# A change to a kernel

A Trainium2 kernel in Tile for eight cores. Each change is traced through the code before it is run; then its result is given, and at the end why.

## The inputs

From the reference program:

~~~python
kernel_name = 'mk_adj_resnorm_d1_adj_r2_e8f7cf'
~~~

The reference program's inputs, by name, type and shape, before any split over the cores:

~~~text
x: bfloat16 [32, 256, 384]
adj: bfloat16 [32, 256, 256]
L0_gnn_wq: bfloat16 [384, 384]
L0_gnn_bq: bfloat16 [384]
L0_gnn_wk: bfloat16 [384, 384]
L0_gnn_bk: bfloat16 [384]
L0_gnn_wv: bfloat16 [384, 384]
L0_gnn_bv: bfloat16 [384]
L0_gnn_wo: bfloat16 [384, 384]
L0_gnn_bo: bfloat16 [384]
L0_gnn_w1: bfloat16 [384, 1536]
L0_gnn_b1: bfloat16 [1536]
L0_gnn_w2: bfloat16 [1536, 384]
L0_gnn_b2: bfloat16 [384]
L0_gnn_alpha1: bfloat16 [384]
L0_gnn_gamma1: bfloat16 [384]
L0_gnn_alpha2: bfloat16 [384]
L0_gnn_gamma2: bfloat16 [384]
~~~

## The kernel

This version passes the check below.

~~~python
import concourse.bass as bass
from concourse import mybir
from concourse.libnrt import PhysicalAddress, get_fabric, logical_to_physical_core_id
BF = mybir.dt.bfloat16
F32 = mybir.dt.float32
ACT = mybir.ActivationFunctionType
ALU = mybir.AluOpType
NB, T, D, H, DH, F = 4, 256, 384, 8, 48, 1536
TOK = NB * T
SCALE = DH ** -0.5
def input_shard_spec():
    c = ("core_a", "core_b", "hbm")
    return {"x": (c, None, None), "adj": (c, None, None)}
def kernel(tc, ins, outs):
    nc = tc.nc
    out = outs[0]
    g = {k[7:]: v for k, v in ins.items() if k.startswith("L0_gnn_")}
    x, adj = ins["x"], ins["adj"]
    xf = x[:, :, :].rearrange("b t d -> (b t) d")
    with (
        tc.sbuf_pool(name="const", bufs=1) as cp,
        tc.sbuf_pool(name="work", bufs=2) as wp,
        tc.psum_pool(name="psA", bufs=2) as psA,
        tc.psum_pool(name="psB", bufs=2) as psB,
        tc.psum_pool(name="psT", bufs=2) as psT,
    ):
        xt = cp.tile([128, 8, D], BF, name="xt")
        wqk = wp.tile([128, 2, 3, D], BF, name="wqk", tag="pT")
        wq, wk = wqk[:, 0], wqk[:, 1]
        wv = cp.tile([128, 3, D], BF, name="wv")
        wo = cp.tile([128, 3, D], BF, name="wo")
        w1 = cp.tile([128, 3, F], BF, name="w1")
        w2 = cp.tile([128, 12, D], BF, name="w2")
        ad = wp.tile([128, NB, 2, T], BF, name="ad", tag="pT")
        R = cp.tile([8, 128], BF, name="R")
        R2 = cp.tile([18, 128], BF, name="R2")
        warm = cp.tile([128, 512], BF, name="warm")
        eps = cp.tile([128, 2], F32, name="eps")
        ident = cp.tile([128, 128], BF, name="ident")
        ones = cp.tile([128, 128], BF, name="ones")
        wqp = cp.tile([128, 3, H, 64], BF, name="wqp")
        wkp = cp.tile([128, 3, H, 64], BF, name="wkp")
        va = cp.tile([128, 8, H, 50], BF, name="va")
        mhalf = cp.tile([128, 2], F32, name="mhalf")
        kw = {k: g[k][:, :].rearrange("(c p) f -> p c f", p=128) for k in ("wq", "wk", "wv", "wo", "w1", "w2")}
        xk = xf.rearrange("(n p) d -> p n d", p=128)
        nc.vector.memset(warm[:], 0.0)
        nc.vector.memset(R[:], 0.0)
        nc.gpsimd.memset(ones[:], 1.0)
        nc.sync.dma_start(out=xt[:, 0:4], in_=xk[:, 0:4])
        nc.scalar.dma_start(out=wq, in_=kw["wq"])
        nc.sync.dma_start(out=wk, in_=kw["wk"])
        nc.gpsimd.affine_select(out=ident[:], in_=ones[:], compare_op=ALU.is_equal, fill=0.0,
                                base=0, pattern=[[-1, 128]], channel_multiplier=1)
        for i, v_ in enumerate(("bq", "bk")):
            nc.scalar.dma_start(out=R[4 * i:4 * i + 4, :].rearrange("q (j e) -> q j e", j=2)[:, :, 0:DH],
                                in_=g[v_][:].rearrange("(q j d) -> q j d", q=4, j=2))
        for (v_, a, n) in (("bv", 8, 3), ("gamma1", 11, 3), ("b1", 14, 12)):
            nc.gpsimd.dma_start(out=R2[a - 8:a - 8 + n, :], in_=g[v_][:].rearrange("(n p) -> n p", p=128))
        nc.sync.dma_start(out=wv[:], in_=kw["wv"])
        nc.sync.dma_start(out=ad[:, 0:2], in_=adj[0:2, :, :].rearrange("b (n p) k -> p b n k", p=128))
        nc.sync.dma_start(out=xt[:, 4:8], in_=xk[:, 4:8])
        nc.sync.dma_start(out=ad[:, 2:4], in_=adj[2:4, :, :].rearrange("b (n p) k -> p b n k", p=128))
        nc.sync.dma_start(out=wo[:], in_=kw["wo"])
        rows = {}
        def load_row(v_):
            t_ = cp.tile([128, D], BF, name="r_" + v_)
            nc.sync.dma_start(out=t_[:], in_=g[v_][:].unsqueeze(0).broadcast_to([128, D]))
            rows[v_] = t_
        for v_ in ("bo", "alpha1", "gamma1", "b2"):
            load_row(v_)
        nc.sync.dma_start(out=w1[:], in_=kw["w1"])
        for v_ in ("alpha2", "gamma2"):
            load_row(v_)
        nc.sync.dma_start(out=w2[:], in_=kw["w2"])
        nc.vector.memset(wqp[:, :, :, DH:64], 0.0)
        nc.vector.memset(wkp[:, :, :, DH:64], 0.0)
        nc.vector.memset(va[:, :, :, DH:DH + 1], 1.0)
        nc.vector.memset(mhalf[:], -0.5)
        nc.vector.memset(eps[:, 0:1], 1e-6)
        nc.vector.memset(eps[:, 1:2], 1e-5)
        nc.vector.tensor_copy(wqp[:, :, :, 0:DH], wq.rearrange("p c (h e) -> p c h e", h=H))
        nc.vector.tensor_copy(wkp[:, :, :, 0:DH], wk.rearrange("p c (h e) -> p c h e", h=H))
        cols = cp.tile([128, 8], F32, name="cols")
        cols2 = cp.tile([128, 18], F32, name="cols2")
        bqs = cp.tile([128, 4], F32, name="bqs")
        bvb = cp.tile([128, 3, 128], BF, name="bvb")
        def warm_up(k):
            pw = psA.tile([128, 2, 512], F32, name="s")
            for i in range(k):
                nc.tensor.matmul(pw[:, i % 2, :], warm[:, 0:128], warm[:], start=True, stop=True)
        def columns1():
            ptr = psT.tile([128, 8], BF, name="tp")
            nc.tensor.transpose(ptr[:], R[:], ident[0:8, 0:8])
            nc.vector.tensor_copy(cols[:], ptr[:])
            nc.vector.tensor_scalar(bqs[:], cols[:, 0:4], SCALE, None, ALU.mult)
        def columns2():
            ptr = psT.tile([128, 18], BF, name="tp")
            nc.tensor.transpose(ptr[:], R2[:], ident[0:18, 0:18])
            nc.vector.tensor_copy(cols2[:], ptr[:])
            nc.vector.tensor_copy(bvb[:], ptr[:, 0:3].unsqueeze(2).broadcast_to([128, 3, 128]))
        qT = [cp.tile([128, 4, 512], BF, name=f"qT{i}") for i in range(2)]
        kT = [cp.tile([128, 4, 512], BF, name=f"kT{i}") for i in range(2)]
        ea = [cp.tile([128, 2, T], BF, name=f"ea{b}") for b in range(NB)]
        sums = cp.tile([128, 8, H], F32, name="sums")
        xT = [cp.tile([128, 3, 512], BF, name=f"xT{i}") for i in range(2)]
        x1T = [cp.tile([128, 3, 512], BF, name=f"x1T{i}") for i in range(2)]
        x1b = [cp.tile([128, D], BF, name=f"x1b{i}") for i in range(8)]
        xb = [cp.tile([128, D], BF, name=f"xb{i}") for i in range(8)]
        xg = [cp.tile([128, D], BF, name=f"xg{i}") for i in range(8)]
        every = cp.tile([128, 56, D], BF, name="every")
        mine = cp.tile([128, 8, D], BF, name="mine")
        rbo = cp.tile([128, D], BF, name="rbo")
        g1b = cp.tile([128, D], BF, name="g1b")
        def rstd(ssq, n, scale, eps):
            v_ = wp.tile([128, n], F32, name="rv")
            nc.gpsimd.tensor_scalar(v_[:], ssq, scale, eps, ALU.mult, ALU.add)
            r_ = wp.tile([128, n], F32, name="rr")
            nc.gpsimd.tensor_tensor(r_[:], v_[:], mhalf[:, 0:n], ALU.pow)
            return r_
        def rstd_act(ssq, scale, which):
            v_ = wp.tile([128, 1], F32, name="rv")
            nc.scalar.activation(v_[:], ssq, ACT.Sqrt, bias=eps[:, which:which + 1], scale=scale)
            r_ = wp.tile([128, 1], F32, name="rr")
            nc.vector.reciprocal(r_[:], v_[:])
            return r_
        def x_transpose(n):
            pt = psT.tile([128, 3, 128], BF, name="tp")
            for c in range(3):
                nc.tensor.transpose(pt[:, c, :], xt[:, n, c * 128:(c + 1) * 128], ident[:])
            dst = xT[n // 4][:, :, (n % 4) * 128:(n % 4 + 1) * 128]
            if n % 2:
                nc.scalar.copy(dst, pt[:])
            else:
                nc.vector.tensor_copy(dst, pt[:])
        def adj_transpose(b):
            pa = psT.tile([128, 2, 2, 128], BF, name="tp")
            for kt in range(2):
                for qt in range(2):
                    nc.tensor.transpose(pa[:, kt, qt, :], ad[:, b, qt, kt * 128:(kt + 1) * 128], ident[:])
            nc.scalar.activation(ea[b][:], pa[:].rearrange("p k n t -> p k (n t)"), ACT.Exp)
        def qk(hf, pr, evacuate=True):
            ps = psA.tile([128, 2, 512], F32, name="s")
            for i, w_ in enumerate((wqp, wkp)):
                for c in range(3):
                    nc.tensor.matmul(ps[:, i, :], w_[:, c, 2 * pr:2 * pr + 2, :].rearrange("p h e -> p (h e)"),
                                     xT[hf][:, c, :], start=(c == 0), stop=(c == 2))
            if evacuate:
                qk_evacuate(hf, pr, ps)
            return ps
        def qk_evacuate(hf, pr, ps):
            nc.scalar.activation(qT[hf][:, pr], ps[:, 0, :], ACT.Identity, bias=bqs[:, pr:pr + 1], scale=SCALE)
            nc.vector.tensor_scalar(kT[hf][:, pr], ps[:, 1, :], cols[:, 4 + pr:5 + pr], None, ALU.add)
        def vproj(n):
            ps = psB.tile([128, D], F32, name="mm")
            for c in range(3):
                nc.tensor.matmul(ps[:], xT[n // 4][:, c, (n % 4) * 128:(n % 4 + 1) * 128], wv[:, c, :],
                                 start=(c == 0), stop=(c == 2))
            nc.vector.tensor_copy(va[:, n, :, 0:DH], ps[:].rearrange("p (h e) -> p h e", h=H))
        pTs = {}
        def scores(b, pr):
            o = b % 2 * T
            if pr == 0:
                pTs[b] = wp.tile([128, H, 2, T], BF, name="pT", tag="pT")
            ps = psA.tile([128, 2, 512], F32, name="s")
            for kt in range(2):
                for j in range(2):
                    nc.tensor.matmul(ps[:, j, kt * 256:(kt + 1) * 256],
                                     kT[b // 2][64 * j:64 * j + 64, pr, o + kt * 128:o + kt * 128 + 128],
                                     qT[b // 2][64 * j:64 * j + 64, pr, o:o + T], start=True, stop=True)
            e_ = wp.tile([128, 2, 512], BF, name="e_")
            nc.scalar.activation(e_[:], ps[:], ACT.Exp)
            nc.vector.tensor_tensor(pTs[b][:, 2 * pr:2 * pr + 2].rearrange("p j k t -> p j (k t)"), e_[:],
                                    ea[b][:].rearrange("p k t -> p (k t)").unsqueeze(1).broadcast_to([128, 2, 512]),
                                    ALU.mult)
        ctxs, xns = {}, {}
        def pv(n):
            b, qt = n // 2, n % 2
            pc = psB.tile([128, H, 49], F32, name="mm")
            for h in range(H):
                for kt in range(2):
                    nc.tensor.matmul(pc[:, h, :], pTs[b][:, h, kt, qt * 128:(qt + 1) * 128],
                                     va[:, 2 * b + kt, h, 0:49], start=(kt == 0), stop=(kt == 1))
            nc.vector.tensor_copy(sums[:, n, :], pc[:, :, 48])
            rs = wp.tile([128, H], F32, name="rs")
            nc.vector.reciprocal(rs[:], sums[:, n, :])
            ctxs[n] = wp.tile([128, H, DH], BF, name="ctx")
            nc.vector.tensor_tensor(ctxs[n][:], pc[:, :, 0:DH], rs[:].unsqueeze(2).broadcast_to([128, H, DH]), ALU.mult)
        def ctx_transpose(n):
            pt = psT.tile([128, 3, 128], BF, name="tp")
            c2 = ctxs[n][:].rearrange("p h e -> p (h e)")
            for c in range(3):
                nc.tensor.transpose(pt[:, c, :], c2[:, c * 128:(c + 1) * 128], ident[:])
            ctxs[n] = wp.tile([128, 3, 128], BF, name="ctxT")
            nc.scalar.copy(ctxs[n][:], pt[:])
        def wo_norm(n):
            po = psB.tile([128, D], F32, name="mm")
            for c in range(3):
                nc.tensor.matmul(po[:], ctxs[n][:, c, :], wo[:, c, :], start=(c == 0), stop=(c == 2))
            y = wp.tile([128, D], BF, name="y")
            nc.vector.tensor_tensor(y[:], po[:], xb[n][:], ALU.add)
            sq = wp.tile([128, D], BF, name="sq")
            ssq = wp.tile([128, 1], F32, name="ssq")
            nc.scalar.activation(sq[:], y[:], ACT.Square, accum_out=ssq[:])
            r_ = rstd(ssq[:], 1, 1.0 / D, 1e-6)
            xns[n] = wp.tile([128, D], BF, name="xn")
            nc.vector.scalar_tensor_tensor(xns[n][:], y[:], r_[:], rows["alpha1"][:], ALU.mult, ALU.mult)
            nc.gpsimd.tensor_tensor(x1b[n][:], xns[n][:], g1b[:], ALU.add)
        def x1_transpose(n):
            pt = psT.tile([128, 3, 128], BF, name="tp")
            for c in range(3):
                nc.tensor.transpose(pt[:, c, :], xns[n][:, c * 128:(c + 1) * 128], ident[:])
            nc.vector.tensor_tensor(x1T[n // 4][:, :, (n % 4) * 128:(n % 4 + 1) * 128], pt[:],
                                    cols2[:, 3:6].unsqueeze(2).broadcast_to([128, 3, 128]), ALU.add)
        hTs = {}
        def ff1(gr, part):
            w = 256 if gr else 512
            k = 1024 // w
            if part == 0:
                hTs[gr] = wp.tile([128, 12, w], BF, name="hT", tag="hT")
            src = x1T[1][:, :, (gr - 1) * 256:gr * 256] if gr else x1T[0][:]
            ps = psA.tile([128, k, w], F32, name="s")
            for j in range(k):
                m = k * part + j
                for c in range(3):
                    nc.tensor.matmul(ps[:, j, :], w1[:, c, m * 128:(m + 1) * 128], src[:, c],
                                     start=(c == 0), stop=(c == 2))
                nc.scalar.activation(hTs[gr][:, m, :], ps[:, j, :], ACT.Silu, bias=cols2[:, 6 + m:7 + m])
        def residual_g(n):
            nc.gpsimd.tensor_tensor(xg[n][:], xt[:, n], rows["gamma2"][:], ALU.add)
        def ff2(n):
            residual_g(n)
            gr, i = (n // 2 - 1, n % 2) if n > 3 else (0, n)
            pz = psB.tile([128, D], F32, name="mm")
            for m in range(12):
                nc.tensor.matmul(pz[:], hTs[gr][:, m, i * 128:(i + 1) * 128], w2[:, m, :], start=(m == 0), stop=(m == 11))
            y2 = wp.tile([128, D], BF, name="y2")
            nc.vector.tensor_tensor(y2[:], pz[:], x1b[n][:], ALU.add)
            sq = wp.tile([128, D], BF, name="sq")
            ssq = wp.tile([128, 1], F32, name="ssq")
            nc.scalar.activation(sq[:], y2[:], ACT.Square, accum_out=ssq[:])
            r_ = rstd_act(ssq[:], 1.0 / D, 0) if n > 5 else rstd(ssq[:], 1, 1.0 / D, 1e-6)
            v1 = wp.tile([128, D], BF, name="v1")
            nc.vector.tensor_tensor(v1[:], y2[:], rows["alpha2"][:], ALU.mult)
            v = wp.tile([128, D], BF, name="v")
            nc.vector.scalar_tensor_tensor(v[:], v1[:], r_[:], xg[n][:], ALU.mult, ALU.add)
            st = wp.tile([128, 6], F32, name="st")
            nc.vector.bn_stats(st[:], v[:])
            mv = wp.tile([128, 2], F32, name="mv")
            nc.vector.bn_aggr(mv[:], st[:])
            r2 = rstd_act(mv[:, 1:2], 1.0, 1) if n > 5 else rstd(mv[:, 1:2], 1, 1.0, 1e-5)
            nc.vector.tensor_scalar(mine[:, n, :], v[:], mv[:, 0:1], r2[:], ALU.subtract, ALU.mult)
        def row_const():
            pr_ = psB.tile([128, D], F32, name="mm")
            for c in range(3):
                nc.tensor.matmul(pr_[:], bvb[:, c, :], wo[:, c, :], start=(c == 0), stop=(c == 2))
            nc.vector.tensor_tensor(rbo[:], pr_[:], rows["bo"][:], ALU.add)
            nc.gpsimd.tensor_tensor(g1b[:], rows["gamma1"][:], rows["b2"][:], ALU.add)
        def residual_b(n):
            nc.gpsimd.tensor_tensor(xb[n][:], xt[:, n], rbo[:], ALU.add)
        steps = """
        WU12 XT0 XT1 XT2 XT3 QC AT0 QK01 S00 QK02 S01 AT1 QK03 S02 VP0 S03 VP1 S10 VP2 S11 VP3 S12 AT2 AT3 S13
        RC RB0 RB1 XT4 XT5 PV0 XT6 PV1 XT7 QK10 CT0 CT1 RB2 RB3 QK11 WO0 WO1 PV2 QK12 PV3 XN0 QK13 XN1 CT2 CT3 VP4 WO2
        VP5 WO3 VP6 VP7 XN2 XN3 FA00 FA01 FA02 FA03 FA04 FA05 RB4 RB5
        S20 S21 FB0 S22 S23 S30 FB1 PV4 S31 PV5 S32 CT4 FB2 CT5 S33 WO4 PV6 WO5 PV7 FB3 CT6 CT7 RB6 RB7 XN4 XN5 WO6 WO7
        FA10 FA11 XN6 FA12 XN7 FB4 FB5 FA20 FA21 FA22 FB6 FB7
        """.split()
        def qk_first():
            ps = qk(0, 0, False)
            columns1()
            columns2()
            qk_evacuate(0, 0, ps)
        call = dict(QC=qk_first, WU=warm_up, XT=x_transpose, AT=adj_transpose, QK=qk, S=scores, VP=vproj, PV=pv, CT=ctx_transpose, WO=wo_norm,
                    XN=x1_transpose, FA=ff1, FB=ff2, RC=row_const, RB=residual_b, RG=residual_g)
        def run(names):
            for st_ in names:
                k = st_.rstrip("0123456789")
                arg = st_[len(k):]
                call[k](*([int(arg)] if k == "WU" else (int(c) for c in arg)))
        ov = out[:, :, :].rearrange("(r b) (t p) d -> r p (b t) d", b=NB, p=128)
        fabric = get_fabric()
        pieces = ((0, 2), (2, 4), (4, 5), (5, 6), (6, 7), (7, 8))
        def exchange(cc, which):
            for arm in tc.SwitchCoreId([mybir.EngineType.Pool, mybir.EngineType.SP]):
                rank = arm.logical % 8
                first = arm.logical - rank
                def address(r):
                    return PhysicalAddress.from_phys(logical_to_physical_core_id(first + r, arm.node_id_4),
                                                     node_id=arm.node_id_4)
                def mask(r):
                    me, to = address(r), address(0)
                    return fabric.reachable_engines(me.rid, int(me.se_id), to.rid, int(to.se_id))
                for gi in which:
                    lo, hi = pieces[gi]
                    w = hi - lo
                    if rank:
                        to = address(0)
                        cc.remote_dma(every[:, lo * 7 + (rank - 1) * w: lo * 7 + rank * w, :], mine[:, lo:hi, :],
                                      remote_sem=cc.sems[gi], pid=to.pnc, routing_id=to.rid, dma_engine_mask=mask(rank))
                    else:
                        nc.sync.dma_start(out=ov[0, :, lo:hi], in_=mine[:, lo:hi, :])
                        if gi == 0:
                            cc.wait_entry_barrier(synchronizes=[every[:]])
                        cc.wait_inc(cc.sems[gi], sum(bin(mask(r)).count("1") for r in range(1, 8)), acquire=[every[:]])
                        got = every[:, lo * 7:hi * 7].rearrange("p (r t) d -> p r t d", t=w)
                        for t in range(w):
                            nc.sync.dma_start(out=ov[1:8, :, lo + t].rearrange("r p d -> p r d"), in_=got[:, :, t])
        cut1 = steps.index("XN4")
        with tc.collective(replica_groups=[list(range(8))], shared_outs=[every[:]], sems=len(pieces)) as cc:
            run(steps[:cut1])
            exchange(cc, [0, 1])
            run(steps[cut1:])
            exchange(cc, [2, 3, 4, 5])
~~~

## The check

Each version is built for the chip and then run in the instruction-level simulator with its race detector on. The run must end, and the outputs must be finite and agree with the reference within bounds. A version can fail by a data race, a semaphore race, a deadlock, NaN or inf, wrong values, a read of memory that it has not written, or a refusal by the build. The simulator fills memory that was never written with NaN and refuses most reads of bytes that still belong to an earlier tile. Tile gives a tile its slot at its first write; tiles of one tag take their slots in the order in which the code first writes them, while other ready work may be reordered; a deadlock over slots is found when the kernel is built.

## Change 1, to the kernel above

~~~diff
--- before.py
+++ after.py
@@ -1,4 +1,3 @@
-import concourse.bass as bass
 from concourse import mybir
 from concourse.libnrt import PhysicalAddress, get_fabric, logical_to_physical_core_id
 BF = mybir.dt.bfloat16
@@ -8,6 +7,122 @@
 NB, T, D, H, DH, F = 4, 256, 384, 8, 48, 1536
 TOK = NB * T
 SCALE = DH ** -0.5
+ORDERED = {mybir.EngineType.PE, mybir.EngineType.Activation, mybir.EngineType.DVE, mybir.EngineType.Pool}
+class Op:
+    pass
+class Schedule:
+    def __init__(self):
+        self.ops, self.spec, self.tiles, self.arrival, self.order = [], {}, {}, {}, []
+    def op(self, eng, dur, fn, reads, writes, uses=(), table=None, boost=0):
+        o = Op()
+        o.eng, o.dur, o.fn, o.reads, o.writes, o.table, o.boost = eng, dur, fn, list(reads), list(writes), table, boost
+        o.temps = [k for k in dict.fromkeys([*reads, *writes, *uses])]
+        self.ops.append(o)
+    def arrange(self, tables):
+        ops = self.ops
+        writers, users = {}, {}
+        for i, o in enumerate(ops):
+            o.i = i
+            o.temps = [k for k in o.temps if k in self.spec]
+            for k in o.temps:
+                users.setdefault(k, []).append(i)
+            for k in o.writes:
+                writers.setdefault(k, []).append(i)
+        for o in ops:
+            o.pre = {w for k in o.reads for w in writers.get(k, ()) if w != o.i}
+            o.ready0 = max([self.arrival.get(k, 0) for k in o.reads] + [0])
+        for a, b in zip(tables, tables[1:]):
+            last = [o.i for o in ops if o.table == a]
+            for o in ops:
+                if o.table == b:
+                    o.pre |= set(last)
+        post = [[] for _ in ops]
+        for o in ops:
+            for p in o.pre:
+                post[p].append(o.i)
+        for o in ops:
+            o.rank = None
+        def rank(i):
+            o = ops[i]
+            if o.rank is None:
+                o.rank = o.dur + 100 + o.boost + max([rank(j) for j in post[i]] + [0])
+            return o.rank
+        for o in ops:
+            rank(o.i)
+        free = {o.eng: 0 for o in ops}
+        end = [None] * len(ops)
+        held, left = {}, {k: len(u) for k, u in users.items()}
+        freed = {}
+        todo = set(range(len(ops)))
+        waiting = {i: len(ops[i].pre) for i in todo}
+        avail = {i for i in todo if not waiting[i]}
+        loaded = tables[0]
+        while todo:
+            best = {}
+            for i in avail:
+                o = ops[i]
+                t = max([free[o.eng], o.ready0] + [end[p] + (60 if ops[p].eng == o.eng else 110) for p in o.pre])
+                need = {}
+                for k in o.temps:
+                    if k not in held:
+                        tag, bufs = self.spec[k][3:5]
+                        need.setdefault(tag, []).append(bufs)
+                blocked = False
+                for tag, l in need.items():
+                    hist = freed.setdefault(tag, [])
+                    for extra in range(len(l)):
+                        j = len(hist) + extra - l[0]
+                        if j >= 0:
+                            if j >= len(hist) or hist[j][0] is None:
+                                blocked = True
+                            else:
+                                t = max(t, hist[j][0] + 110)
+                if blocked:
+                    continue
+                if o.table and o.table != loaded:
+                    t += 1300
+                best.setdefault(o.eng, []).append((t, -o.rank, i))
+            choice = None
+            for eng, l in best.items():
+                t0 = min(l)[0]
+                c = min((r, t, i) for t, r, i in l if t <= t0 + 60)
+                if choice is None or c[1] < choice[0]:
+                    choice = (c[1], c[2])
+            if choice is None:
+                raise RuntimeError("no operation can be placed")
+            t, i = choice
+            o = ops[i]
+            if o.table:
+                loaded = o.table
+            for k in o.temps:
+                if k not in held:
+                    cell = [None]
+                    held[k] = cell
+                    freed[self.spec[k][3]].append(cell)
+            end[i] = free[o.eng] = t + o.dur
+            o.start = t
+            for k in o.temps:
+                left[k] -= 1
+                if not left[k]:
+                    held[k][0] = max(end[u] for u in users[k])
+            self.order.append(i)
+            todo.discard(i)
+            avail.discard(i)
+            for j in post[i]:
+                waiting[j] -= 1
+                if not waiting[j]:
+                    avail.add(j)
+        self.length = max(end)
+    def position(self, key):
+        return next(n for n, i in enumerate(self.order) if key in self.ops[i].writes)
+    def emit(self, a, b):
+        for i in self.order[a:b]:
+            o = self.ops[i]
+            for k in o.temps:
+                if k not in self.tiles:
+                    pool, shape, dt, tag, bufs = self.spec[k]
+                    self.tiles[k] = pool.tile(shape, dt, name="t_" + k.replace(".", "_"), tag=tag, bufs=bufs)
+            o.fn()
 def input_shard_spec():
     c = ("core_a", "core_b", "hbm")
     return {"x": (c, None, None), "adj": (c, None, None)}
@@ -31,7 +146,7 @@
         wo = cp.tile([128, 3, D], BF, name="wo")
         w1 = cp.tile([128, 3, F], BF, name="w1")
         w2 = cp.tile([128, 12, D], BF, name="w2")
-        ad = wp.tile([128, NB, 2, T], BF, name="ad", tag="pT")
+        ad = cp.tile([128, NB, 2, T], BF, name="ad")
         R = cp.tile([8, 128], BF, name="R")
         R2 = cp.tile([18, 128], BF, name="R2")
         warm = cp.tile([128, 512], BF, name="warm")
@@ -79,204 +194,251 @@
         nc.vector.memset(mhalf[:], -0.5)
         nc.vector.memset(eps[:, 0:1], 1e-6)
         nc.vector.memset(eps[:, 1:2], 1e-5)
-        nc.vector.tensor_copy(wqp[:, :, :, 0:DH], wq.rearrange("p c (h e) -> p c h e", h=H))
-        nc.vector.tensor_copy(wkp[:, :, :, 0:DH], wk.rearrange("p c (h e) -> p c h e", h=H))
         cols = cp.tile([128, 8], F32, name="cols")
         cols2 = cp.tile([128, 18], F32, name="cols2")
         bqs = cp.tile([128, 4], F32, name="bqs")
         bvb = cp.tile([128, 3, 128], BF, name="bvb")
-        def warm_up(k):
-            pw = psA.tile([128, 2, 512], F32, name="s")
-            for i in range(k):
-                nc.tensor.matmul(pw[:, i % 2, :], warm[:, 0:128], warm[:], start=True, stop=True)
-        def columns1():
-            ptr = psT.tile([128, 8], BF, name="tp")
-            nc.tensor.transpose(ptr[:], R[:], ident[0:8, 0:8])
-            nc.vector.tensor_copy(cols[:], ptr[:])
-            nc.vector.tensor_scalar(bqs[:], cols[:, 0:4], SCALE, None, ALU.mult)
-        def columns2():
-            ptr = psT.tile([128, 18], BF, name="tp")
-            nc.tensor.transpose(ptr[:], R2[:], ident[0:18, 0:18])
-            nc.vector.tensor_copy(cols2[:], ptr[:])
-            nc.vector.tensor_copy(bvb[:], ptr[:, 0:3].unsqueeze(2).broadcast_to([128, 3, 128]))
         qT = [cp.tile([128, 4, 512], BF, name=f"qT{i}") for i in range(2)]
         kT = [cp.tile([128, 4, 512], BF, name=f"kT{i}") for i in range(2)]
         ea = [cp.tile([128, 2, T], BF, name=f"ea{b}") for b in range(NB)]
         sums = cp.tile([128, 8, H], F32, name="sums")
         xT = [cp.tile([128, 3, 512], BF, name=f"xT{i}") for i in range(2)]
         x1T = [cp.tile([128, 3, 512], BF, name=f"x1T{i}") for i in range(2)]
-        x1b = [cp.tile([128, D], BF, name=f"x1b{i}") for i in range(8)]
         xb = [cp.tile([128, D], BF, name=f"xb{i}") for i in range(8)]
+        x1b = xb
         xg = [cp.tile([128, D], BF, name=f"xg{i}") for i in range(8)]
         every = cp.tile([128, 56, D], BF, name="every")
         mine = cp.tile([128, 8, D], BF, name="mine")
         rbo = cp.tile([128, D], BF, name="rbo")
         g1b = cp.tile([128, D], BF, name="g1b")
-        def rstd(ssq, n, scale, eps):
-            v_ = wp.tile([128, n], F32, name="rv")
-            nc.gpsimd.tensor_scalar(v_[:], ssq, scale, eps, ALU.mult, ALU.add)
-            r_ = wp.tile([128, n], F32, name="rr")
-            nc.gpsimd.tensor_tensor(r_[:], v_[:], mhalf[:, 0:n], ALU.pow)
-            return r_
-        def rstd_act(ssq, scale, which):
-            v_ = wp.tile([128, 1], F32, name="rv")
-            nc.scalar.activation(v_[:], ssq, ACT.Sqrt, bias=eps[:, which:which + 1], scale=scale)
-            r_ = wp.tile([128, 1], F32, name="rr")
-            nc.vector.reciprocal(r_[:], v_[:])
-            return r_
+        sch = Schedule()
+        op, tl = sch.op, sch.tiles
+        PE, AC, DV, PO = "PE", "ACT", "DVE", "POOL"
+        def temp(key, pool, shape, dt, tag, bufs):
+            sch.spec[key] = (pool, shape, dt, tag, bufs)
+        for k, t in dict(x0=3300, wq=4100, wk=5000, R=6200, ad0=7700, wv=6900, x1=8800, ad1=9500, wo=10400, R2=10500,
+                         bo=11000, alpha1=11300, gamma1=11600, b2=11900, w1=15500, alpha2=16000, gamma2=16400,
+                         w2=20000).items():
+            sch.arrival[k] = t
+        def matmuls(lst):
+            for dst, l, r, st, sp in lst:
+                nc.tensor.matmul(dst, l, r, start=st, stop=sp)
+        def warm_up(k):
+            temp("warm", psA, [128, 2, 512], F32, "s", 2)
+            op(PE, 4000, lambda: matmuls([(tl["warm"][:, i % 2, :], warm[:, 0:128], warm[:], True, True)
+                                          for i in range(k)]), (), ["warm"], boost=1e9)
+        def setup():
+            op(DV, 369, lambda: nc.vector.tensor_copy(wqp[:, :, :, 0:DH], wq.rearrange("p c (h e) -> p c h e", h=H)),
+               ["wq"], ["wqp"])
+            op(DV, 369, lambda: nc.vector.tensor_copy(wkp[:, :, :, 0:DH], wk.rearrange("p c (h e) -> p c h e", h=H)),
+               ["wk"], ["wkp"])
+            temp("c1", psT, [128, 8], BF, "tp", 2)
+            op(PE, 30, lambda: nc.tensor.transpose(tl["c1"][:], R[:], ident[0:8, 0:8]), ["R"], ["c1"])
+            def f():
+                nc.vector.tensor_copy(cols[:], tl["c1"][:])
+                nc.vector.tensor_scalar(bqs[:], cols[:, 0:4], SCALE, None, ALU.mult)
+            op(DV, 200, f, ["c1"], ["cols"])
+            temp("c2", psT, [128, 18], BF, "tp", 2)
+            op(PE, 30, lambda: nc.tensor.transpose(tl["c2"][:], R2[:], ident[0:18, 0:18]), ["R2"], ["c2"])
+            def f2():
+                nc.vector.tensor_copy(cols2[:], tl["c2"][:])
+                nc.vector.tensor_copy(bvb[:], tl["c2"][:, 0:3].unsqueeze(2).broadcast_to([128, 3, 128]))
+            op(DV, 600, f2, ["c2"], ["cols2"])
+            temp("rc", psB, [128, D], F32, "mm", 2)
+            op(PE, 576, lambda: matmuls([(tl["rc"][:], bvb[:, c, :], wo[:, c, :], c == 0, c == 2) for c in range(3)]),
+               ["cols2", "wo"], ["rc"])
+            op(DV, 469, lambda: nc.vector.tensor_tensor(rbo[:], tl["rc"][:], rows["bo"][:], ALU.add), ["rc", "bo"], ["rbo"])
+            op(PO, 864, lambda: nc.gpsimd.tensor_tensor(g1b[:], rows["gamma1"][:], rows["b2"][:], ALU.add),
+               ["gamma1", "b2"], ["g1b"])
         def x_transpose(n):
-            pt = psT.tile([128, 3, 128], BF, name="tp")
-            for c in range(3):
-                nc.tensor.transpose(pt[:, c, :], xt[:, n, c * 128:(c + 1) * 128], ident[:])
+            t = f"xt{n}"
+            temp(t, psT, [128, 3, 128], BF, "tp", 2)
+            def f():
+                for c in range(3):
+                    nc.tensor.transpose(tl[t][:, c, :], xt[:, n, c * 128:(c + 1) * 128], ident[:])
+            op(PE, 192, f, [f"x{n // 4}"], [t])
             dst = xT[n // 4][:, :, (n % 4) * 128:(n % 4 + 1) * 128]
             if n % 2:
-                nc.scalar.copy(dst, pt[:])
+                op(AC, 371, lambda: nc.scalar.copy(dst, tl[t][:]), [t], [f"xT{n}"])
             else:
-                nc.vector.tensor_copy(dst, pt[:])
+                op(DV, 265, lambda: nc.vector.tensor_copy(dst, tl[t][:]), [t], [f"xT{n}"])
+            op(PO, 864, lambda: nc.gpsimd.tensor_tensor(xb[n][:], xt[:, n], rbo[:], ALU.add), [f"x{n // 4}", "rbo"], [f"xb{n}"])
+            op(PO, 864, lambda: nc.gpsimd.tensor_tensor(xg[n][:], xt[:, n], rows["gamma2"][:], ALU.add),
+               [f"x{n // 4}", "gamma2"], [f"xg{n}"])
         def adj_transpose(b):
-            pa = psT.tile([128, 2, 2, 128], BF, name="tp")
-            for kt in range(2):
-                for qt in range(2):
-                    nc.tensor.transpose(pa[:, kt, qt, :], ad[:, b, qt, kt * 128:(kt + 1) * 128], ident[:])
-            nc.scalar.activation(ea[b][:], pa[:].rearrange("p k n t -> p k (n t)"), ACT.Exp)
-        def qk(hf, pr, evacuate=True):
-            ps = psA.tile([128, 2, 512], F32, name="s")
-            for i, w_ in enumerate((wqp, wkp)):
+            t = f"at{b}"
+            temp(t, psT, [128, 2, 2, 128], BF, "tp", 2)
+            def f():
+                for kt in range(2):
+                    for qt in range(2):
+                        nc.tensor.transpose(tl[t][:, kt, qt, :], ad[:, b, qt, kt * 128:(kt + 1) * 128], ident[:])
+            op(PE, 256, f, [f"ad{b // 2}"], [t])
+            op(AC, 478, lambda: nc.scalar.activation(ea[b][:], tl[t][:].rearrange("p k n t -> p k (n t)"), ACT.Exp),
+               [t], [f"ea{b}"], table="exp")
+        def qk(hf, pr):
+            t = f"qk{hf}{pr}"
+            temp(t, psA, [128, 2, 512], F32, "s", 2)
+            for i, (w_, k) in enumerate(((wqp, "wqp"), (wkp, "wkp"))):
+                op(PE, 768, lambda i=i, w_=w_: matmuls([
+                    (tl[t][:, i, :], w_[:, c, 2 * pr:2 * pr + 2, :].rearrange("p h e -> p (h e)"), xT[hf][:, c, :],
+                     c == 0, c == 2) for c in range(3)]), [f"xT{n}" for n in range(4 * hf, 4 * hf + 4)] + [k], [t, f"{t}.{i}"])
+            op(AC, 571, lambda: nc.scalar.activation(qT[hf][:, pr], tl[t][:, 0, :], ACT.Identity, bias=bqs[:, pr:pr + 1],
+                                                     scale=SCALE), [f"{t}.0", "cols"], [f"qT{hf}{pr}"], uses=[t])
+            op(DV, 658, lambda: nc.vector.tensor_scalar(kT[hf][:, pr], tl[t][:, 1, :], cols[:, 4 + pr:5 + pr], None,
+                                                        ALU.add), [f"{t}.1", "cols"], [f"kT{hf}{pr}"], uses=[t])
+        def vproj(n):
+            t = f"v{n}"
+            temp(t, psB, [128, D], F32, "mm", 2)
+            op(PE, 576, lambda: matmuls([(tl[t][:], xT[n // 4][:, c, (n % 4) * 128:(n % 4 + 1) * 128], wv[:, c, :],
+                                          c == 0, c == 2) for c in range(3)]), [f"xT{n}", "wv"], [t])
+            op(DV, 465, lambda: nc.vector.tensor_copy(va[:, n, :, 0:DH], tl[t][:].rearrange("p (h e) -> p h e", h=H)),
+               [t], [f"va{n}"])
+        def scores(b, pr):
+            t, e, p = f"s{b}{pr}", f"e{b}{pr}", f"pT{b}"
+            o = b % 2 * T
+            temp(t, psA, [128, 2, 512], F32, "s", 2)
+            temp(e, wp, [128, 2, 512], BF, "e_", 2)
+            temp(p, wp, [128, H, 2, T], BF, "pT", 2)
+            q_, k_ = qT[b // 2], kT[b // 2]
+            op(PE, 280, lambda: matmuls([
+                (tl[t][:, j, kt * 256:(kt + 1) * 256], k_[64 * j:64 * j + 64, pr, o + kt * 128:o + kt * 128 + 128],
+                 q_[64 * j:64 * j + 64, pr, o:o + T], True, True) for kt in range(2) for j in range(2)]),
+               [f"qT{b // 2}{pr}", f"kT{b // 2}{pr}"], [t])
+            op(AC, 904, lambda: nc.scalar.activation(tl[e][:], tl[t][:], ACT.Exp), [t], [e], table="exp")
+            op(DV, 602, lambda: nc.vector.tensor_tensor(
+                tl[p][:, 2 * pr:2 * pr + 2].rearrange("p j k t -> p j (k t)"), tl[e][:],
+                ea[b][:].rearrange("p k t -> p (k t)").unsqueeze(1).broadcast_to([128, 2, 512]), ALU.mult),
+               [e, f"ea{b}"], [p])
+        def rstd(src, key, out, scale, e, act):
+            temp("v" + out, wp, [128, 1], F32, "rv", 4)
+            temp(out, wp, [128, 1], F32, "rr", 4)
+            v_ = "v" + out
+            if act:
+                op(AC, 188, lambda: nc.scalar.activation(tl[v_][:], src(), ACT.Sqrt, bias=eps[:, e:e + 1], scale=scale),
+                   [key], [v_], table="sqrt")
+                op(DV, 75, lambda: nc.vector.reciprocal(tl[out][:], tl[v_][:]), [v_], [out])
+            else:
+                def f():
+                    nc.gpsimd.tensor_scalar(tl[v_][:], src(), scale, (1e-6, 1e-5)[e], ALU.mult, ALU.add)
+                    nc.gpsimd.tensor_tensor(tl[out][:], tl[v_][:], mhalf[:, 0:1], ALU.pow)
+                op(PO, 700, f, [key], [out], uses=[v_])
+        def square_sum(y, q, w):
+            temp("q" + w, wp, [128, D], BF, "sq", 2)
+            temp(w, wp, [128, 1], F32, "ssq", 4)
+            op(AC, 506, lambda: nc.scalar.activation(tl["q" + w][:], tl[y][:], ACT.Square, accum_out=tl[w][:]),
+               [y], ["q" + w, w])
+        def attend(n):
+            b, qt = n // 2, n % 2
+            p, pc, c_, ct, tp1, tp2, po, y, xn = (f"{k}{n}" for k in
+                                                  ("pT", "pc", "ctx", "ctxT", "tpa", "tpb", "po", "y", "xn"))
+            p = f"pT{b}"
+            temp(pc, psB, [128, H, 49], F32, "mm", 2)
+            temp(c_, wp, [128, H, DH], BF, "ctx", 3)
+            temp("rs" + c_, wp, [128, H], F32, "rs", 3)
+            op(PE, 700, lambda: matmuls([
+                (tl[pc][:, h, :], tl[p][:, h, kt, qt * 128:(qt + 1) * 128], va[:, 2 * b + kt, h, 0:49], kt == 0, kt == 1)
+                for h in range(H) for kt in range(2)]), [p, f"va{2 * b}", f"va{2 * b + 1}"], [pc])
+            def f():
+                rs = tl["rs" + c_]
+                nc.vector.tensor_copy(sums[:, n, :], tl[pc][:, :, 48])
+                nc.vector.reciprocal(rs[:], sums[:, n, :])
+                nc.vector.tensor_tensor(tl[c_][:], tl[pc][:, :, 0:DH], rs[:].unsqueeze(2).broadcast_to([128, H, DH]), ALU.mult)
+            op(DV, 800, f, [pc], [c_], uses=["rs" + c_])
+            temp(tp1, psT, [128, 3, 128], BF, "tp", 2)
+            temp(ct, wp, [128, 3, 128], BF, "ctxT", 3)
+            def f2():
+                c2 = tl[c_][:].rearrange("p h e -> p (h e)")
                 for c in range(3):
-                    nc.tensor.matmul(ps[:, i, :], w_[:, c, 2 * pr:2 * pr + 2, :].rearrange("p h e -> p (h e)"),
-                                     xT[hf][:, c, :], start=(c == 0), stop=(c == 2))
-            if evacuate:
-                qk_evacuate(hf, pr, ps)
-            return ps
-        def qk_evacuate(hf, pr, ps):
-            nc.scalar.activation(qT[hf][:, pr], ps[:, 0, :], ACT.Identity, bias=bqs[:, pr:pr + 1], scale=SCALE)
-            nc.vector.tensor_scalar(kT[hf][:, pr], ps[:, 1, :], cols[:, 4 + pr:5 + pr], None, ALU.add)
-        def vproj(n):
-            ps = psB.tile([128, D], F32, name="mm")
-            for c in range(3):
-                nc.tensor.matmul(ps[:], xT[n // 4][:, c, (n % 4) * 128:(n % 4 + 1) * 128], wv[:, c, :],
-                                 start=(c == 0), stop=(c == 2))
-            nc.vector.tensor_copy(va[:, n, :, 0:DH], ps[:].rearrange("p (h e) -> p h e", h=H))
-        pTs = {}
-        def scores(b, pr):
-            o = b % 2 * T
-            if pr == 0:
-                pTs[b] = wp.tile([128, H, 2, T], BF, name="pT", tag="pT")
-            ps = psA.tile([128, 2, 512], F32, name="s")
-            for kt in range(2):
-                for j in range(2):
-                    nc.tensor.matmul(ps[:, j, kt * 256:(kt + 1) * 256],
-                                     kT[b // 2][64 * j:64 * j + 64, pr, o + kt * 128:o + kt * 128 + 128],
-                                     qT[b // 2][64 * j:64 * j + 64, pr, o:o + T], start=True, stop=True)
-            e_ = wp.tile([128, 2, 512], BF, name="e_")
-            nc.scalar.activation(e_[:], ps[:], ACT.Exp)
-            nc.vector.tensor_tensor(pTs[b][:, 2 * pr:2 * pr + 2].rearrange("p j k t -> p j (k t)"), e_[:],
-                                    ea[b][:].rearrange("p k t -> p (k t)").unsqueeze(1).broadcast_to([128, 2, 512]),
-                                    ALU.mult)
-        ctxs, xns = {}, {}
-        def pv(n):
-            b, qt = n // 2, n % 2
-            pc = psB.tile([128, H, 49], F32, name="mm")
-            for h in range(H):
-                for kt in range(2):
-                    nc.tensor.matmul(pc[:, h, :], pTs[b][:, h, kt, qt * 128:(qt + 1) * 128],
-                                     va[:, 2 * b + kt, h, 0:49], start=(kt == 0), stop=(kt == 1))
-            nc.vector.tensor_copy(sums[:, n, :], pc[:, :, 48])
-            rs = wp.tile([128, H], F32, name="rs")
-            nc.vector.reciprocal(rs[:], sums[:, n, :])
-            ctxs[n] = wp.tile([128, H, DH], BF, name="ctx")
-            nc.vector.tensor_tensor(ctxs[n][:], pc[:, :, 0:DH], rs[:].unsqueeze(2).broadcast_to([128, H, DH]), ALU.mult)
-        def ctx_transpose(n):
-            pt = psT.tile([128, 3, 128], BF, name="tp")
-            c2 = ctxs[n][:].rearrange("p h e -> p (h e)")
-            for c in range(3):
-                nc.tensor.transpose(pt[:, c, :], c2[:, c * 128:(c + 1) * 128], ident[:])
-            ctxs[n] = wp.tile([128, 3, 128], BF, name="ctxT")
-            nc.scalar.copy(ctxs[n][:], pt[:])
-        def wo_norm(n):
-            po = psB.tile([128, D], F32, name="mm")
-            for c in range(3):
-                nc.tensor.matmul(po[:], ctxs[n][:, c, :], wo[:, c, :], start=(c == 0), stop=(c == 2))
-            y = wp.tile([128, D], BF, name="y")
-            nc.vector.tensor_tensor(y[:], po[:], xb[n][:], ALU.add)
-            sq = wp.tile([128, D], BF, name="sq")
-            ssq = wp.tile([128, 1], F32, name="ssq")
-            nc.scalar.activation(sq[:], y[:], ACT.Square, accum_out=ssq[:])
-            r_ = rstd(ssq[:], 1, 1.0 / D, 1e-6)
-            xns[n] = wp.tile([128, D], BF, name="xn")
-            nc.vector.scalar_tensor_tensor(xns[n][:], y[:], r_[:], rows["alpha1"][:], ALU.mult, ALU.mult)
-            nc.gpsimd.tensor_tensor(x1b[n][:], xns[n][:], g1b[:], ALU.add)
-        def x1_transpose(n):
-            pt = psT.tile([128, 3, 128], BF, name="tp")
-            for c in range(3):
-                nc.tensor.transpose(pt[:, c, :], xns[n][:, c * 128:(c + 1) * 128], ident[:])
-            nc.vector.tensor_tensor(x1T[n // 4][:, :, (n % 4) * 128:(n % 4 + 1) * 128], pt[:],
-                                    cols2[:, 3:6].unsqueeze(2).broadcast_to([128, 3, 128]), ALU.add)
-        hTs = {}
-        def ff1(gr, part):
-            w = 256 if gr else 512
+                    nc.tensor.transpose(tl[tp1][:, c, :], c2[:, c * 128:(c + 1) * 128], ident[:])
+            op(PE, 192, f2, [c_], [tp1])
+            op(AC, 371, lambda: nc.scalar.copy(tl[ct][:], tl[tp1][:]), [tp1], [ct])
+            temp(po, psB, [128, D], F32, "mm", 2)
+            temp(y, wp, [128, D], BF, "y", 3)
+            op(PE, 576, lambda: matmuls([(tl[po][:], tl[ct][:, c, :], wo[:, c, :], c == 0, c == 2) for c in range(3)]),
+               [ct, "wo"], [po])
+            op(DV, 469, lambda: nc.vector.tensor_tensor(tl[y][:], tl[po][:], xb[n][:], ALU.add), [po, f"xb{n}"], [y])
+            square_sum(y, None, f"ssa{n}")
+            rstd(lambda: tl[f"ssa{n}"][:], f"ssa{n}", f"ra{n}", 1.0 / D, 0, False)
+            temp(xn, wp, [128, D], BF, "xn", 3)
+            op(DV, 529, lambda: nc.vector.scalar_tensor_tensor(tl[xn][:], tl[y][:], tl[f"ra{n}"][:], rows["alpha1"][:],
+                                                               ALU.mult, ALU.mult), [y, f"ra{n}", "alpha1"], [xn])
+            op(PO, 864, lambda: nc.gpsimd.tensor_tensor(x1b[n][:], tl[xn][:], g1b[:], ALU.add), [xn, "g1b"], [f"x1b{n}"])
+            temp(tp2, psT, [128, 3, 128], BF, "tp", 2)
+            def f3():
+                for c in range(3):
+                    nc.tensor.transpose(tl[tp2][:, c, :], tl[xn][:, c * 128:(c + 1) * 128], ident[:])
+            op(PE, 192, f3, [xn], [tp2])
+            op(DV, 469, lambda: nc.vector.tensor_tensor(
+                x1T[n // 4][:, :, (n % 4) * 128:(n % 4 + 1) * 128], tl[tp2][:],
+                cols2[:, 3:6].unsqueeze(2).broadcast_to([128, 3, 128]), ALU.add), [tp2, "cols2"], [f"x1T{n}"])
+        GROUPS = ((0, 1, 2, 3), (4, 5), (6, 7))
+        def ff1(gr):
+            w = 128 * len(GROUPS[gr])
             k = 1024 // w
-            if part == 0:
-                hTs[gr] = wp.tile([128, 12, w], BF, name="hT", tag="hT")
+            h = f"hT{gr}"
+            temp(h, wp, [128, 12, w], BF, "hT", 2)
             src = x1T[1][:, :, (gr - 1) * 256:gr * 256] if gr else x1T[0][:]
-            ps = psA.tile([128, k, w], F32, name="s")
-            for j in range(k):
-                m = k * part + j
-                for c in range(3):
-                    nc.tensor.matmul(ps[:, j, :], w1[:, c, m * 128:(m + 1) * 128], src[:, c],
-                                     start=(c == 0), stop=(c == 2))
-                nc.scalar.activation(hTs[gr][:, m, :], ps[:, j, :], ACT.Silu, bias=cols2[:, 6 + m:7 + m])
-        def residual_g(n):
-            nc.gpsimd.tensor_tensor(xg[n][:], xt[:, n], rows["gamma2"][:], ALU.add)
+            for m in range(12):
+                t = f"f{gr}_{m // k}"
+                if m % k == 0:
+                    temp(t, psA, [128, k, w], F32, "s", 2)
+                op(PE, 3 * w // 2, lambda m=m, t=t: matmuls([
+                    (tl[t][:, m % k, :], w1[:, c, m * 128:(m + 1) * 128], src[:, c], c == 0, c == 2) for c in range(3)]),
+                   [f"x1T{n}" for n in GROUPS[gr]] + ["w1"], [f"{t}.{m}"], uses=[t])
+                op(AC, 571 if w == 512 else 358, lambda m=m, t=t: nc.scalar.activation(
+                    tl[h][:, m, :], tl[t][:, m % k, :], ACT.Silu, bias=cols2[:, 6 + m:7 + m]),
+                   [f"{t}.{m}", "cols2"], [h, f"{h}.{m}"], uses=[t], table="silu")
         def ff2(n):
-            residual_g(n)
-            gr, i = (n // 2 - 1, n % 2) if n > 3 else (0, n)
-            pz = psB.tile([128, D], F32, name="mm")
-            for m in range(12):
-                nc.tensor.matmul(pz[:], hTs[gr][:, m, i * 128:(i + 1) * 128], w2[:, m, :], start=(m == 0), stop=(m == 11))
-            y2 = wp.tile([128, D], BF, name="y2")
-            nc.vector.tensor_tensor(y2[:], pz[:], x1b[n][:], ALU.add)
-            sq = wp.tile([128, D], BF, name="sq")
-            ssq = wp.tile([128, 1], F32, name="ssq")
-            nc.scalar.activation(sq[:], y2[:], ACT.Square, accum_out=ssq[:])
-            r_ = rstd_act(ssq[:], 1.0 / D, 0) if n > 5 else rstd(ssq[:], 1, 1.0 / D, 1e-6)
-            v1 = wp.tile([128, D], BF, name="v1")
-            nc.vector.tensor_tensor(v1[:], y2[:], rows["alpha2"][:], ALU.mult)
-            v = wp.tile([128, D], BF, name="v")
-            nc.vector.scalar_tensor_tensor(v[:], v1[:], r_[:], xg[n][:], ALU.mult, ALU.add)
-            st = wp.tile([128, 6], F32, name="st")
-            nc.vector.bn_stats(st[:], v[:])
-            mv = wp.tile([128, 2], F32, name="mv")
-            nc.vector.bn_aggr(mv[:], st[:])
-            r2 = rstd_act(mv[:, 1:2], 1.0, 1) if n > 5 else rstd(mv[:, 1:2], 1, 1.0, 1e-5)
-            nc.vector.tensor_scalar(mine[:, n, :], v[:], mv[:, 0:1], r2[:], ALU.subtract, ALU.mult)
-        def row_const():
-            pr_ = psB.tile([128, D], F32, name="mm")
-            for c in range(3):
-                nc.tensor.matmul(pr_[:], bvb[:, c, :], wo[:, c, :], start=(c == 0), stop=(c == 2))
-            nc.vector.tensor_tensor(rbo[:], pr_[:], rows["bo"][:], ALU.add)
-            nc.gpsimd.tensor_tensor(g1b[:], rows["gamma1"][:], rows["b2"][:], ALU.add)
-        def residual_b(n):
-            nc.gpsimd.tensor_tensor(xb[n][:], xt[:, n], rbo[:], ALU.add)
-        steps = """
-        WU12 XT0 XT1 XT2 XT3 QC AT0 QK01 S00 QK02 S01 AT1 QK03 S02 VP0 S03 VP1 S10 VP2 S11 VP3 S12 AT2 AT3 S13
-        RC RB0 RB1 XT4 XT5 PV0 XT6 PV1 XT7 QK10 CT0 CT1 RB2 RB3 QK11 WO0 WO1 PV2 QK12 PV3 XN0 QK13 XN1 CT2 CT3 VP4 WO2
-        VP5 WO3 VP6 VP7 XN2 XN3 FA00 FA01 FA02 FA03 FA04 FA05 RB4 RB5
-        S20 S21 FB0 S22 S23 S30 FB1 PV4 S31 PV5 S32 CT4 FB2 CT5 S33 WO4 PV6 WO5 PV7 FB3 CT6 CT7 RB6 RB7 XN4 XN5 WO6 WO7
-        FA10 FA11 XN6 FA12 XN7 FB4 FB5 FA20 FA21 FA22 FB6 FB7
-        """.split()
-        def qk_first():
-            ps = qk(0, 0, False)
-            columns1()
-            columns2()
-            qk_evacuate(0, 0, ps)
-        call = dict(QC=qk_first, WU=warm_up, XT=x_transpose, AT=adj_transpose, QK=qk, S=scores, VP=vproj, PV=pv, CT=ctx_transpose, WO=wo_norm,
-                    XN=x1_transpose, FA=ff1, FB=ff2, RC=row_const, RB=residual_b, RG=residual_g)
-        def run(names):
-            for st_ in names:
-                k = st_.rstrip("0123456789")
-                arg = st_[len(k):]
-                call[k](*([int(arg)] if k == "WU" else (int(c) for c in arg)))
+            gr = 0 if n < 4 else n // 2 - 1
+            i = n if n < 4 else n % 2
+            h, pz, y2, v1, v, st, mv = f"hT{gr}", f"pz{n}", f"y2{n}", f"va2_{n}", f"vv{n}", f"st{n}", f"mv{n}"
+            temp(pz, psB, [128, D], F32, "mm", 2)
+            for q in range(3):
+                op(PE, 768, lambda q=q: matmuls([(tl[pz][:], tl[h][:, m, i * 128:(i + 1) * 128], w2[:, m, :], m == 0, m == 11)
+                                                 for m in range(4 * q, 4 * q + 4)]),
+                   [f"{h}.{m}" for m in range(4 * q, 4 * q + 4)] + ["w2"] + ([f"{pz}.{q - 1}"] if q else []),
+                   [f"{pz}.{q}"], uses=[pz, h])
+            for k, tag in ((y2, "y2"), (v1, "v1"), (v, "v")):
+                temp(k, wp, [128, D], BF, tag, 2)
+            act = n > 5
+            op(DV, 469, lambda: nc.vector.tensor_tensor(tl[y2][:], tl[pz][:], x1b[n][:], ALU.add),
+               [f"{pz}.2", f"x1b{n}"], [y2], uses=[pz])
+            square_sum(y2, None, f"ssb{n}")
+            rstd(lambda: tl[f"ssb{n}"][:], f"ssb{n}", f"rb{n}", 1.0 / D, 0, act)
+            op(DV, 269, lambda: nc.vector.tensor_tensor(tl[v1][:], tl[y2][:], rows["alpha2"][:], ALU.mult), [y2, "alpha2"], [v1])
+            op(DV, 529, lambda: nc.vector.scalar_tensor_tensor(tl[v][:], tl[v1][:], tl[f"rb{n}"][:], xg[n][:], ALU.mult, ALU.add),
+               [v1, f"rb{n}", f"xg{n}"], [v])
+            temp(st, wp, [128, 6], F32, "st", 2)
+            temp(mv, wp, [128, 2], F32, "mv", 3)
+            def f():
+                nc.vector.bn_stats(tl[st][:], tl[v][:])
+                nc.vector.bn_aggr(tl[mv][:], tl[st][:])
+            op(DV, 670, f, [v], [mv], uses=[st])
+            rstd(lambda: tl[mv][:, 1:2], mv, f"rl{n}", 1.0, 1, act)
+            op(DV, 290, lambda: nc.vector.tensor_scalar(mine[:, n, :], tl[v][:], tl[mv][:, 0:1], tl[f"rl{n}"][:],
+                                                        ALU.subtract, ALU.mult), [v, mv, f"rl{n}"], [f"mine{n}"],
+               boost=(8 - n) * 2500)
+        warm_up(12)
+        setup()
+        for n in range(8):
+            x_transpose(n)
+        for b in range(NB):
+            adj_transpose(b)
+        for hf in range(2):
+            for pr in range(4):
+                qk(hf, pr)
+        for n in range(8):
+            vproj(n)
+        for b in range(NB):
+            for pr in range(4):
+                scores(b, pr)
+        for n in range(8):
+            attend(n)
+        for gr in range(3):
+            ff1(gr)
+        for n in range(8):
+            ff2(n)
+        sch.arrange(tables=("exp", "silu", "sqrt"))
         ov = out[:, :, :].rearrange("(r b) (t p) d -> r p (b t) d", b=NB, p=128)
         fabric = get_fabric()
         pieces = ((0, 2), (2, 4), (4, 5), (5, 6), (6, 7), (7, 8))
@@ -305,9 +467,12 @@
                         got = every[:, lo * 7:hi * 7].rearrange("p (r t) d -> p r t d", t=w)
                         for t in range(w):
                             nc.sync.dma_start(out=ov[1:8, :, lo + t].rearrange("r p d -> p r d"), in_=got[:, :, t])
-        cut1 = steps.index("XN4")
+        groups = (([0], "mine1"), ([1], "mine3"), ([2, 3], "mine5"), ([4, 5], "mine7"))
         with tc.collective(replica_groups=[list(range(8))], shared_outs=[every[:]], sems=len(pieces)) as cc:
-            run(steps[:cut1])
-            exchange(cc, [0, 1])
-            run(steps[cut1:])
-            exchange(cc, [2, 3, 4, 5])
+            done = 0
+            for which, key in groups:
+                end = sch.position(key) + 1
+                with tc.manual_schedule(engines=ORDERED):
+                    sch.emit(done, end)
+                done = end
+                exchange(cc, which)
~~~

### Trace

1. The diff, hunk by hunk.
   - `import concourse.bass as bass` goes.
   - `ORDERED`, `Op` and `Schedule` arrive: a list scheduler run in Python, then `emit` in its order.
   - `ad` moves from `wp` tag `pT` to `cp`.
   - The two weight copies move into scheduled operations.
   - `x1b = xb` merges eight buffers.
   - Every compute step becomes an `op(...)` with keys and `temp(...)` specs. Tags `ctx`, `ctxT`, `y`, `xn`, `rs` and `mv` get 3 slots; `rv`, `rr` and `ssq` get 4.
   - The exchange runs four times, cut at `mine1`, `mine3`, `mine5` and `mine7`, with each emission under `tc.manual_schedule`.

2. Import. The body names `mybir`, `PhysicalAddress`, `get_fabric` and `logical_to_physical_core_id`; no `bass.` remains in it. Closed.

3. SBUF, in bytes per partition.
   - `cp`: xt 6144, wv and wo 4608, w1 and w2 18432, ad 4096, R, R2, warm, ident and ones 2048, five small tiles about 224. Running total 35552.
   - Then wqp and wkp 6144, va 6400, six rows 4608, bvb 768, qT and kT 16384, ea 4096, sums 256. Running total 74208.
   - Then xT and x1T 12288, xb and xg 12288, every 43008, mine 6144, rbo and g1b 1536. Total 149472.
   - `wp`: pT 2×8192, e_ 2×2048, hT 2×12288, four tags of 3×768 = 9216, four of 2×768 = 6144, which is 60416. Twenty small slots at 32 add 640.
   - The sum is 210528. The Trainium skill gives about 208 KiB usable, which leaves about 2,300. The old sum is about 1280 lower: +4096 for ad, −6144 for x1b, +3072 and 256 for extra slots. It fits.

4. PSUM. `s` is [128,2,512] F32, or `k*w` = 1024 F32, two banks by 2 slots = 4. `mm` takes 2 and `tp` takes 2. Eight banks, unchanged.

5. Does any key collide, so that a lambda finds another tile? `v{n}` is the vproj PSUM tile; the rstd temporaries are `vra0`, `vrb0` and `vrl0`; the ff2 ones are `va2_0` and `vv0`. `y{n}` runs y0..y7 and `y2{n}` runs y20..y27. `e{b}{pr}` is e00..e33 and the adjacency keys are ea0..ea3. `xt0`, `xT0`, `x0`, `xn0` and `x1T0` all differ. No clash.

6. Loop capture. `qk` binds `i=i, w_=w_`, `ff1` binds `m=m, t=t`, and `ff2` binds `q=q`. The other lambdas close over names fixed per call. In `setup`, `f` and `f2` are separate. Closed.

7. Is each read preceded in emission by its write? `o.pre` holds every writer of each read key.
   - `pv` reads `pT{b}`, which has four writers, and both `va` keys.
   - `qk` reads four `xT{n}` keys and its weight.
   - The evacuations read `cols`, whose operation also writes `bqs`.
   - Silu reads `cols2`. `rc` reads `cols2`, whose operation writes `bvb`.
   - `ff2` part q reads four `h.m` keys and `pz.{q-1}`.
   - The last operation reads `v`, `mv` and `rl`.
   - Inputs without an operation are loaded by DMAs written above `arrange`, so the arrival guesses affect only the order. Each read has its write first.

8. `x1b = xb`. Can the Pool add overwrite xb[n] before `y` has read it? The add reads `xn{n}`, which reads `y{n}`, whose operation read xb[n]. ff2 then reads `x1b{n}`. The order is by true data dependence.

9. PSUM groups. `pz` is split into three operations, with start at m=0 and stop at m=11. Other matmuls may fall between them, but pz owns its bank, so no other `first_mm` clears its bits. For w=256 two ff1 groups share a bank, yet each group's three matmuls form one operation; a later start clears bits and not data, as the Trainium skill states for PSUM. Values hold.

10. Slots. Can emission need a slot whose holder has users emitted later? In `arrange`, the tile at index m of a tag is placed only if `hist[m - bufs][0]` is set, which happens when `left[k]` reaches 0, so all its users are already in `order`. The live count stays within bufs, and emission replays that order. One gap: `wqk` also uses tag `pT` and the model does not know it. Real order: wqk, pT0, pT1, pT2, pT3. pT1 needs wqk's slot; the last readers of wqk are the `wqp` and `wkp` copies, which precede qk, scores and hence every pT write. pT2 waits for pT0, as modelled. No cycle.

11. Can the model itself stop at `raise RuntimeError("no operation can be placed")`?
    - Attention: blocking the chain ctx → tp → ctxT → mm needs 3+2+3+2 = 10 tokens in flight, and there are 8.
    - `e_`: both slots held by b=2 and b=3 while a b=0 exp is missing, with `pT0` first on `pT` and `pT1` second, would stick. Scores of b=0 and b=1 rank higher, through attend and x1T into the first silu. s20 also needs a 1536-long qk10 and its evacuation, by which time s13 is ready. Unlikely.
    - `rr`: four `rb` results held while two `v` tiles wait for `rl` would stick; the `(8 - n) * 2500` boost makes the older `rl` win Pool.
    - `hT2` waits for ff2 of 0–3, which uses `mm` and Pool, with no later table needed.
    - Tables: exp precedes silu precedes sqrt; no exp depends on silu. No stop found, though the greedy run cannot be replayed in full by hand.

12. Do the cuts cover what each exchange reads? Piece 0 reads mine[:, 0:2] and the cut is at `mine1`, so mine0 must come earlier. Ranks fall by at least 2500 per n all along ff2, `mm` has two slots, and n=0 enters each engine first; the same holds for 2 before 3, 4 before 5, and 6 before 7. The last cut at `mine7` leaves no needed operation behind, as only the chains into mine matter. An inversion would read unwritten bytes; the boost argues against it.

13. Exchange semaphores. Each gi 0..5 is used once, on `cc.sems[gi]`, and the entry barrier stays at gi 0, the first piece. The only data that senders wait for are their own mine rows, so no core waits on a later exchange of another. Pool work after an exchange does not feed that exchange.

14. Operands. Pool operations touch SBUF only: xt, rbo, g1b, mv, ssq and other SBUF tiles. PSUM sources stay with ACT and DVE, one PSUM input each. Transposes write BF into BF tiles. The enum names in `ORDERED` and `bufs=` on `tile` belong to the builder, whose lines are not printed; nothing printed contradicts them.

15. Weighing. The riskiest new access is the read of mine[:, 0:2] after the `mine1` cut, closed by `boost=(8 - n) * 2500`. Slot deadlock is closed by `left[k]` reaching 0 before reuse. Remaining doubt lies in the greedy placement and the tight but sufficient SBUF. The forecast is a pass.

Verdict before the run: it passes the check (chance of passing: 77 in 100).

### Result

The version passed the check.

## Why change 1 passed

A near version deadlocked:

~~~text
concourse.bass_interp.DeadlockException: Deadlock detected!
Tile t_pT1_387 (needed by I-388, InstTensorTensor from kernel.py::308) is waiting for a slot of tag 'pT' of pool 'work' (bufs=2); all of that tag's slots are held by ad_115, t_pT0_329.
Tile t_e12_406 (needed by I-407, InstActivation from kernel.py::307) is waiting for a slot of tag 'e_' of pool 'work' (bufs=2); all of that tag's slots are held by t_e10_373, t_e11_394.
Tile t_pc0_423 (needed by I-424, InstMatmult from kernel.py::225) is waiting for a slot of tag 'mm' of pool 'psB' (bufs=2); all of that tag's slots are held by t_rc_382, t_v5_366.
[cut]
~~~

From that version to this one:

~~~diff
--- before.py
+++ after.py
@@ -147,5 +147,5 @@
         w1 = cp.tile([128, 3, F], BF, name="w1")
         w2 = cp.tile([128, 12, D], BF, name="w2")
-        ad = wp.tile([128, NB, 2, T], BF, name="ad", tag="pT")
+        ad = cp.tile([128, NB, 2, T], BF, name="ad")
         R = cp.tile([8, 128], BF, name="R")
         R2 = cp.tile([18, 128], BF, name="R2")
@@ -205,6 +205,6 @@
         xT = [cp.tile([128, 3, 512], BF, name=f"xT{i}") for i in range(2)]
         x1T = [cp.tile([128, 3, 512], BF, name=f"x1T{i}") for i in range(2)]
-        x1b = [cp.tile([128, D], BF, name=f"x1b{i}") for i in range(8)]
         xb = [cp.tile([128, D], BF, name=f"xb{i}") for i in range(8)]
+        x1b = xb
         xg = [cp.tile([128, D], BF, name=f"xg{i}") for i in range(8)]
         every = cp.tile([128, 56, D], BF, name="every")
~~~

The place that could most easily have broken is tag `pT` of pool `work`, two slots. The scheduler counts only tiles entered in `sch.spec`. `ad` is allocated outside it, so with `tag="pT"` the model believes two slots are open for `pT0` and `pT1` while `ad` really holds one.

The near version shows the result. `t_pT1_387` waits because the slots are held by `ad_115` and `t_pT0_329`. `e10` and `e11` then stay held, since the multiply that would consume `e10` is the stuck writer of `pT1`, and `t_e12_406` waits. The `mm` wait for `pc0`, behind `rc` and `v5`, likely follows from vector work queued behind that multiply. Likely the adjacency transposes still reading `ad` come later in the kept order; the message is cut before it names them.

`ad = cp.tile([128, NB, 2, T], BF, name="ad")` takes `ad` out of the tag. The one unmodelled holder left is `wqk`. Its last readers are the copies that write `wqp` and `wkp`; every `qk`, and so every score and every `pT` write, comes after them.

`x1b = xb` pays for the space: ad adds 4096 bytes, x1b gives back 6144. It is safe because `x1b{n}` is written from `xn{n}`, which needs `y{n}`, the operation that reads `xb[n]`.

On a chip. No chip run of this version is shown, and a pass in the simulator leaves that open.

The trace in hindsight. The forecast was right. Step 10 decided it: it found that the model cannot see an outside tile on `pT` and closed the remaining one, `wqk`, by its readers. It did not say that `ad` on that tag would break the kernel, though step 1 lists the move.

Step 3's "The old sum is about 1280 lower" holds: its own terms, +4096 − 6144 + 3072 + 256, put the new sum 1280 above the old one. 

The pass settles the doubts left in steps 11 and 12: a placement was found, and each cut covered its rows of `mine`. Step 14 rested on builder lines not printed.

To carry over. When a hand-written scheduler models tile slots, check every tag it counts for tiles allocated outside the model, and show that their last readers precede the modelled tiles that need those slots.
